# A change to a kernel

A Trainium2 kernel in raw Bass. Each change is traced through the code before it is run; then its result is given, and at the end why.

## The inputs

From the reference program:

~~~python
kernel_name = 'mk_conv_preact_d4_conv_nchw64_r2_9d4c15'
~~~

The reference program's inputs, by name, type and shape:

~~~text
x: float32 [2, 32, 64, 64]
L0_conv_conv_w: float32 [32, 32, 3, 3]
L0_conv_off_w: float32 [18, 32, 3, 3]
L0_conv_off_b: float32 [18]
L0_conv_mask_w: float32 [9, 32, 3, 3]
L0_conv_mask_b: float32 [9]
L0_conv_gamma: float32 [32]
L0_conv_beta: float32 [32]
L1_conv_weight: float32 [32, 32, 1, 1]
L1_conv_alpha_x: float32 []
L1_conv_alpha_w: float32 []
L2_conv_offset_w: float32 [18, 32, 3, 3]
L2_conv_offset_b: float32 [18]
L2_conv_deform_w: float32 [32, 32, 3, 3]
L2_conv_deform_b: float32 [32]
L3_conv_w1: float32 [32, 32]
L3_conv_b1: float32 [32]
L3_conv_w2: float32 [32, 32]
L3_conv_b2: float32 [32]
L3_conv_w3: float32 [32, 32]
L3_conv_b3: float32 [32]
~~~

## The kernel

This version passes the check below. Parts that the changes do not touch are left out, as marked.

~~~python
import concourse.bass as bass
from concourse import mybir
from contextlib import ExitStack
F32 = mybir.dt.float32
BF16 = mybir.dt.bfloat16
I32 = mybir.dt.int32
U32 = mybir.dt.uint32
ALU = mybir.AluOpType
ACT = mybir.ActivationFunctionType
AXIS_X = mybir.AxisListType.X
B, C, H, W = 2, 32, 64, 64
N = H * W
TAPS = 9
P = 128
TILES = N // P
# ... lines 16 to 19 left out
BLK = 512
NBLK = N // BLK
CORNERS = 4
# ... lines 23 to 29 left out
DEFORMS = 2
SLOTS = 4
# ... lines 32 to 35 left out
BAND_PAIRS = BANDS // 2
ROW_SETS = BAND_ROWS // 4
DENSE = 3
GATHERED = (TILES - 4 * DENSE, TILES)
FIRST_OF = (0, GATHERED[0])
STEPS = DENSE * TAPS
TILE_AT = {1 + 5 * i // 4: i for i in range(GATHERED[0])}
PAIRS = TILES // 2
KEY_QUADS = TILES // 4
FIRST_MERGED = 4
MERGED = (PAIRS - FIRST_MERGED) // 2
# ... lines 47 to 50 left out
NONE_SCORED = [0] * 8
FIRST_FILLS = 16
FILLS_BESIDE = [[0, 1, 2], [3, 4, 5], [6, 7, 8], [9, 10], [11, 12], [13, 14], [15], []]
# ... lines 54 to 59 stand in the diff
    with ctx:
        def sb(name, shape, dt=F32):
            return ctx.enter_context(nc.sbuf_tensor(name, shape, dt))
        def sem(name):
            return ctx.enter_context(nc.semaphore(name))
        quad_table = [[nc.dram_tensor(f"quad_table_{d}_{b}", [QPIX, CORNERS * C], F32, kind="Internal").ap()
# ... lines 66 to 70 left out
        x_of = [xs[C * b:C * b + C, :] for b in range(B)]
# ... lines 72 to 75 left out
        far_corners = y_all[:, at:at + 2 * TAPS * CORNERS * C].rearrange("p (b n) -> p b n", b=B)
        at += 2 * TAPS * CORNERS * C
# ... lines 78 to 89 left out
        work = sb("probs_and_weighted", [P, 4 * BLK + CORNERS * TAPS * C])
        keys = [work[:, KEY_QUADS * P * b:KEY_QUADS * P * (b + 1)] for b in range(B)]
        weighted = work[:, 4 * BLK:4 * BLK + CORNERS * TAPS * C]
        tile_data = sb("tile_data", [P, SLOTS * TAPS * CORNERS * C + B * TILES * TAPS * CORNERS])
        gathered = tile_data[:, 0:SLOTS * TAPS * CORNERS * C].rearrange("p (u n) -> p u n", u=SLOTS)
        corner_w = tile_data[:, SLOTS * TAPS * CORNERS * C:].rearrange("p (t k) -> p t k", t=B * TILES)
# ... lines 96 to 100 left out
        band_cols = sb("band_columns", [P, BAND_PAIRS + ROW_SETS])
# ... lines 102 to 104 left out
        row_w = tile_data[:, SLOTS * TAPS * CORNERS * C:]
# ... lines 106 to 111 left out
        minus_x = sb("minus_x", [P, 1])
        row_shift = sb("row_shift", [P, ROWS4 + 1])
        sampled = sb("sampled", [P, 2, TAPS * C])
        vals = sb("vals", [3 * C, 2, 3 * P])
# ... lines 116 to 122 left out
        conv_w_sb = [sb(f"conv_w_{d}", [3 * C, 3, C]) for d in range(DEFORMS)]
        col = sb("columns", [B * C, 3])
# ... lines 125 to 141 left out
        psum = ctx.enter_context(nc.psum_tensor("psum", [P, 8, BLK], F32))
# ... lines 143 to 163 left out
        band_x, band_id = ([y_all[:, (2 * u + k) * chunk:(2 * u + k + 1) * chunk].rearrange("p (t n) -> p t n", t=3)
# ... lines 165 to 186 left out
        convs_turned = sem("convs_turned"); offs_ready = sem("offs_ready"); indexed = sem("indexed")
        rows_turned = sem("rows_turned"); rows_copied = sem("rows_copied")
# ... lines 189 to 210 left out
        band_dist_x = sem("band_dist_x"); band_hat_x = sem("band_hat_x"); band_dist_y = sem("band_dist_y")
        band_hat_y = sem("band_hat_y"); selected = sem("bands_selected"); band_rows = sem("band_rows_done")
        band_prods = sem("band_products"); band_convs = sem("band_convs"); parts_copied = sem("conv_parts_copied")
# ... lines 214 to 220 stand in the diff
        l1w_tanh = sem("l1w_tanh"); l1w_ready = sem("l1w_ready")
        g3_ready = sem("g3_ready"); filled = sem("bank_filled"); high_taken = sem("high_taken"); fill_read = sem("fill_read")
# ... lines 223 to 233 left out
        def lin(n, scale=1, off=0):
            var, step, start = n
            if isinstance(var, int):
                return (var * step + start) * scale + off
            return var * (step * scale) + (start * scale + off)
        def wait(eng, semaphore, value):
            if not isinstance(value, int) or value > 0:
                eng.wait_ge(semaphore, value)
        NORM_0, NORM_BN, NORM_1, NORM_2, NORM_3 = 0, 1, 2, 3, 4
        BOTH = slice(0, B * C)
        IMAGE = [slice(C * b, C * b + C) for b in range(B)]
        def pair_of(i):
            return (i, 1, 0)
        def slot_of(b, pair, u):
            var, step, start = pair
# ... lines 249 to 253 left out
        def tile_no(b, pair, u):
            var, step, start = pair
            return (var, 2 * step, 2 * start + FIRST_OF[b] + u)
# ... lines 257 to 262 left out
        def fill_bank(b, n):
            if isinstance(n, tuple):
                return SAMPLES if b else FREE + 1
            return SAMPLES if b else SCORES + n % 4
# ... lines 267 to 275 left out
        ROW_BANK = 4
        def rows_at(value, size=1):
            return slice(value, value + size) if isinstance(value, int) else bass.ds(value, size)
# ... lines 279 to 284 stand in the diff
            dst = quads[C * q:C * q + C, b, 0:GRID * PITCH].rearrange("p (y x) -> p y x", x=PITCH)
            dst = dst[:, 1 - dy + y0:1 - dy + y1, 1 - dx:1 - dx + W]
            src = x_of[b].rearrange("p (y x) -> p y x", x=W)[:, y0:y1, :]
            n = NORM_2 if d else NORM_0
            scale, bias = norm[IMAGE[b], n, 0:1], norm[IMAGE[b], n, 1:2]
            if on_scalar:
                return op(dst, src, ACT.Identity, scale=scale, bias=bias)
            return op(dst, src, scale, bias, ALU.mult, ALU.add)
# ... lines 293 to 302 left out
        def before(b, j):
# ... lines 304 to 311 left out
        def _(sp):
            for h in range(2):
                for b in range(B):
                    here = slice(N // 2 * h, N // 2 * (h + 1))
                    sp.dma_start(x_of[b][:, here], x[b].rearrange("c h w -> c (h w)")[:, here]).then_inc(x_loaded[h], 16)
# ... lines 317 to 325 left out
            for d, w in enumerate((conv_w, conv2_w)):
                sp.dma_start(conv_w_sb[d][:, :, :], w.rearrange("g p o -> p g o")).then_inc(consts_loaded, 16)
            for j, v in enumerate((gamma, beta)):
                sp.dma_start(col[0:C, j:j + 1], v).then_inc(consts_loaded, 16)
            for b in range(B):
                sp.dma_start(col[IMAGE[b], 2:3], conv2_b).then_inc(consts_loaded, 16)
# ... lines 332 to 357 left out
            def store_rows(b):
                for g0, g1 in ((0, 3), (3, 6), (6, 9)):
                    t0, t1 = 4 * g0, min(4 * g1, QTILES)
                    sp.wait_ge(rows_copied, 9 * b + g1)
# ... lines 362 to 368 left out
            sp.wait_ge(indexed, 1)
            sp.wait_ge(rows_turned, 9)
            sp.wait_ge(bands_turned, BAND_PAIRS)
            for m in range(STEPS // 3):
                if m == 1:
                    store_rows(1)
                    sp.wait_ge(indexed, B)
                    sp.wait_ge(rows_turned, 9 * B)
                if m >= 2:
                    sp.wait_ge(selected, 3 * (m - 1))
                    sp.wait_ge(band_hat_y, 3 * (m - 1))
                for taps, loaded in (((0, 1), first_bands), ((1, 3), bands_loaded[0])) if m == 0 else (((0, 3), bands_loaded[m % 2]),):
                    row, held = C * (4 - DENSE + m // 3) + 6 * (m % 3) + 2 * taps[0], taps[1] - taps[0]
                    for k, dst, from_x in ((0, band_x, 1), (2, band_id, 0), (1, band_y, 0)):
                        src = bass.AP(band_dram[k].tensor, (row + from_x) * BLK, [[0, P], [2 * BLK, held], [1, BLK]])
                        sp.dma_start(dst[m % 2][:, taps[0]:taps[1], :], src).then_inc(loaded, 16)
            for b in range(B):
                sp.wait_ge(x_final, NBLK * (b + 1))
                sp.dma_start(out[b].rearrange("c h w -> c (h w)"), x_of[b]).then_inc(out_stored, 16)
            sp.wait_ge(out_stored, 16 * B)
        @block.gpsimd
        def _(pool):
            steps = [0]
            def const(ins, ready=None):
# ... lines 393 to 395 left out
                if ready is not None:
# ... lines 397 to 434 left out
            for b in range(B):
                const(pool.iota(minus_x[W * b:W * b + W, :], [[0, 1]], base=-1, channel_multiplier=-1,
# ... lines 437 to 448 left out
            for j in range(BANDS):
                const(pool.memset(band_cols[W * (j % 2):W * (j % 2) + W, j // 2:j // 2 + 1], float(j)))
# ... lines 451 to 512 left out
        def _(v):
# ... lines 514 to 558 left out
            def indices(b):
# ... lines 560 to 563 left out
                mine = slice(FIRST_OF[b], FIRST_OF[b] + GATHERED[b])
                held = GATHERED[b] * TAPS
                cw = corner_w[:, mine, :].rearrange("p t (k y x) -> p (t k) y x", k=TAPS, y=2)
# ... lines 567 to 570 left out
                ff = whole.rearrange("p (t k c) -> p t k c", t=TILES, c=2)[:, 0:GATHERED[b]]
                v.scalar_tensor_tensor(index_f[:, mine, :], ff[:, :, :, 0], float(PITCH), ff[:, :, :, 1],
                                       ALU.mult, ALU.add).then_inc(indexed, 1)
                v.wait_ge(indexed, b + 1)
# ... lines 575 to 616 left out
            def weigh_rows(n, b, ky):
                v.wait_ge(rows_mixed, lin(n, 3, ky + 1))
                if ky == 0:
                    wait(v, halved[b] if b else l0_samples[b], lin(n))
                at = lin(n, 1, TILES * b)
                out4 = MIXED[b].rearrange("p (j k c) -> p k j c", j=ROWS4, c=C)[:, 3 * ky:3 * ky + 3]
                v.tensor_tensor(
                    out4, psum[:, mix_bank(b, ky), 0:TAP3].rearrange("p (k j c) -> p k j c", k=3, c=C),
                    corner_w[:, rows_at(at), 3 * ROWS4 * ky:3 * ROWS4 * (ky + 1)]
                    .rearrange("p a (k j) -> p (a k) j", j=ROWS4)[:, :, :, None].to_broadcast([P, 3, ROWS4, C]),
                    ALU.mult).then_inc(weighed[b], 1)
            def halve_rows(n, b):
                v.wait_ge(weighed[b], lin(n, 3, 3))
                out2 = MIXED[b][:, 0:HALF]
                if b:
                    wait(v, l0_sample_turned[b], lin(n, 1, -1))
                    out2 = halves_1[:, n[2] % 2, :, :].rearrange("p h n -> p (h n)")
                v.tensor_tensor(out2, MIXED[b][:, 0:HALF], MIXED[b][:, HALF:2 * HALF], ALU.add).then_inc(halved[b], 1)
            def sample_rows(n, b):
                v.wait_ge(halved[b], lin(n, 1, 1))
                wait(v, l0_sample_turned[b], lin(n))
# ... lines 638 to 646 left out
            def far_setup():
# ... lines 648 to 656 left out
                for b in range(B):
# ... lines 658 to 672 left out
                    cw = corner_w[:, mine, :].rearrange("p t (k y x) -> p (t k) y x", k=TAPS, y=2)
# ... lines 674 to 682 left out
            def far_pair(n):
                for b in range(B):
                    v.wait_ge(far_gathers[b], lin(n, 16 * TAPS, 16 * TAPS))
                for b in range(B):
                    at = lin(n, 1, TILES * b + 1)
                    last = v.tensor_copy(index_u[:, b, :], index_f[:, rows_at(at), :].rearrange("p a k -> p (a k)"))
                last.then_inc(far_index, 1)
                for b in range(B):
                    v.wait_ge(rows_mixed, lin(n, 3, 3))
                    wait(v, halved[b] if b else l0_samples[b], lin(n))
                    at = lin(n, 1, TILES * b)
                    v.tensor_tensor(
                        MIXED[b].rearrange("p (q k c) -> p k q c", q=CORNERS, c=C),
                        far_corners[:, b, :].rearrange("p (k q c) -> p k q c", k=TAPS, q=CORNERS),
                        corner_w[:, rows_at(at), :].rearrange("p a (k q) -> p (a k) q", q=CORNERS)
                        [:, :, :, None].to_broadcast([P, TAPS, CORNERS, C]), ALU.mult).then_inc(weighed[b], 3)
# ... lines 699 to 701 left out
            def l0_group_stats(g):
                var, stp, start = g
                v.wait_ge(l0_outs_read, lin(g, 4, 4))
                v.bn_stats(conv_stats[:, :, :].rearrange("p j k -> p (j k)")[:, rows_at(lin(g, 6), 6)],
                           g2[:, rows_at(lin(g, BLK), BLK)]).then_inc(conv_stat, 1)
            def sample_l0():
# ... lines 708 to 715 left out
                with v.If(near == 0):
# ... lines 717 to 719 left out
                    with v.Fori(1, GROUPS) as g:
                        for t in range(4):
# ... lines 722 to 733 stand in the diff
                half = 2 * TAPS * C
                v.tensor_tensor(weighted[:, 0:half], weighted[:, 0:half], weighted[:, half:2 * half], ALU.add)\
                    .then_inc(tile_steps, 1)
                v.wait_ge(tile_steps, lin(n, 2, 2))
# ... lines 738 to 750 stand in the diff
                v.wait_ge(outs, lin(tile_no(b, pair, u), 1, 1))
# ... lines 752 to 758 stand in the diff
                v.wait_ge(outs_read, lin((var, stp, start + FIRST_OF[b] // 4), 4, 4))
                kept = stats[IMAGE[b], :, :].rearrange("p j k -> p (j k)")
                v.bn_stats(kept[:, rows_at(lin(j, 6), 6)], x_of[b][:, rows_at(lin(j, BLK), BLK)])\
# ... lines 762 to 786 left out
            def select_bands(n):
                v.wait_ge(band_hat_x, n + 1)
                v.wait_ge(*((bands_loaded[n // 3 % 2], 48 * (n // 6 + 1)) if n else (first_bands, 48)))
                if n >= 2:
# ... lines 791 to 797 stand in the diff
                v.wait_ge(band_rows, ROW_SETS * n + m + 1)
                v.wait_ge(band_hat_y, n + 1)
                if n:
                    v.wait_ge(band_convs, n)
                v.tensor_tensor(band_prod[:, m, :], psum[:, m, :], hat_y[n % 2][:, m, :], ALU.mult).then_inc(band_prods, 1)
            def finish_dense(i):
                v.wait_ge(parts_added, i + 1)
                j = NBLK - DENSE + i
                here = slice(BLK * j, BLK * j + BLK)
                v.scalar_tensor_tensor(x_of[0][:, here], psum[0:C, ADDED_BANK, :], col[0:C, 2:3], x_of[0][:, here],
                                       ALU.add, ALU.add).then_inc(dense_read, 1)
                v.wait_ge(dense_read, i + 1)
# ... lines 810 to 815 stand in the diff
                    tile = TILE_AT.get(n)
                    if n + 1 < STEPS:
                        select_bands(n + 1)
# ... lines 819 to 823 left out
                    if n == 5:
                        v.memset(nm_parts[:, :, :, :], 0.0)
                        v.memset(ones_h[:, :], 1.0)
                        v.tensor_copy(w_rep[:, :, :, :], w123_sb[:, 0:2 * C].rearrange("p (k c) -> p k c", k=2)
# ... lines 828 to 840 stand in the diff
                finish_dense(DENSE - 1)
            def add_relu():
                for q in range(4):
                    here = slice(N // 4 * q, N // 4 * (q + 1))
                    v.wait_ge(bn_out, q + 1)
                    v.tensor_tensor(xs[:, here], xs[:, here], ys[:, here], ALU.add).then_inc(relu_added, 1)
# ... lines 847 to 852 left out
            def l1_normed():
# ... lines 854 to 856 left out
                for b in range(B):
                    for q in range(4):
                        last = v.tensor_scalar(l1_normed_q[C * q:C * q + C, b, :], x_of[b][:, N // 4 * q:N // 4 * (q + 1)],
                                               norm[IMAGE[b], NORM_1, 0:1], norm[IMAGE[b], NORM_1, 1:2],
# ... lines 861 to 866 left out
            def l1_add_out():
                done = []
                for h in range(2):
                    v.wait_ge(l1_mm, B + h + 1)
                    for q in range(4):
                        j = 2 * q + h
                        here = slice(BLK * j, BLK * j + BLK)
                        v.tensor_tensor(xs[:, here], xs[:, here], psum[0:B * C, j, :], ALU.add).then_inc(l1_added, 1)
# ... lines 875 to 880 left out
            def l3_variance():
                v.wait_ge(finished_stat, NBLK)
                v.bn_aggr(mv[IMAGE[0], NORM_3, 0:2], stats[IMAGE[0], 0:NBLK, :]).then_inc(var_ready, 1)
            def l3_normed():
                n, rows = NORM_3, IMAGE[0]
# ... lines 886 to 891 left out
                v.tensor_scalar(g2[0:C, :], x_of[0], norm[rows, n, 0:1], norm[rows, n, 1:2], ALU.mult, ALU.add)\
                    .then_inc(g3_ready, 1)
            def read_fill(b, n, block=None):
                kind, at = ("q", None) if block is not None else fill_kind(n)
                if block is None:
                    block = (0, 0, at)
                lo = lin(block, BLK)
                here = slice(lo, lo + BLK) if isinstance(lo, int) else bass.ds(lo, BLK)
                fills = n if isinstance(n, tuple) else (0, 0, n + FILLS * b)
                bank = psum[:, fill_bank(b, n), :]
                if kind in "qk":
# ... lines 903 to 905 left out
                    dst = (qa if kind == "q" else ka)[b][:, here]
# ... lines 907 to 918 left out
            def prepare_image_1(j, s):
                n, rows = NORM_3 + 1, IMAGE[1]
# ... lines 921 to 943 left out
            def negated(b, j):
                q = queries(b, j)
                v.wait_ge(maxed, lin(q, MAXIMA, MAXIMA))
                wait(v, nm_mm, lin(q))
# ... lines 948 to 960 left out
            def sum_part(b, j, k):
                q = queries(b, j)
                total, inverse, quotient = att_sum[:, 0, :], att_sum[0:C, 1, :], att_sum[IMAGE[b], 2, :]
# ... lines 964 to 973 left out
                else:
                    v.wait_ge(sum_steps, lin(q, SUM_STEPS, 6))
                    at = lin(j, BLK)
                    here = slice(at, at + BLK) if isinstance(at, int) else bass.ds(at, BLK)
                    v.tensor_tensor(x_of[b][:, here], x_of[b][:, here], quotient, ALU.add).then_inc(x_final, 1)
            def take_queries(b, j):
                if isinstance(j[0], int) and j[2] == 0:
                    v.wait_ge(fill_read, FILLS * b + NBLK + 1)
                wait(v, scored, lin(queries(b, j), 2 * KEY_QUADS))
                at = lin(j, BLK)
                here = slice(at, at + BLK) if isinstance(at, int) else bass.ds(at, BLK)
                v.tensor_copy(q_now, q_rep[b][:, here]).then_inc(q_ready, 1)
            def attend(b, j, first=False, last=False, tiles=False, prepare=None, ahead=False):
# ... lines 987 to 994 left out
                for s in range(KEY_QUADS):
                    if prepare is not None:
# ... lines 997 to 999 left out
                    if tiles and s % 2 == 0:
                        weight_corners(1, *merged_pair(j, s // 2))
                        sum_corners(1, *merged_pair(j, s // 2))
# ... lines 1003 to 1007 left out
                    if s and not first:
                        sum_part(*before(b, j), s - 1)
                    if ahead and s == (3 if b else KEY_QUADS - 1):
                        read_fill(b, fill_ahead(b, j), (var, stp, start + 2))
                    if tiles and s == KEY_QUADS - 1:
                        finish(1, *merged_pair(j, 3))
                        finished_block_stats(1, (var, stp, start + FIRST_MERGED // 2))
            def attention(b):
                v.wait_ge(residuals, 1 + 4 * b)
                if b == 0:
                    assert MERGED == NBLK - 2
                    attend(b, (0, 0, 0), first=True, tiles=True, ahead=True)
                    with v.Fori(1, MERGED) as j:
                        attend(b, (j, 1, 0), tiles=True, ahead=True)
# ... lines 1022 to 1025 left out
                else:
                    read_fill(1, FIRST_FILLS - 1)
                    attend(b, (0, 0, 0), ahead=True)
                    with v.Fori(1, NBLK - 2) as j:
                        attend(b, (j, 1, 0), ahead=True)
# ... lines 1031 to 1051 left out
            for b in range(B):
                last = v.tensor_copy(stats[0:C, NBLK * b:NBLK * b + NBLK, :], conv_stats[IMAGE[b], :, :])
            step(last)
            normalise(NORM_BN, IMAGE[0], stats[0:C, :, :], (col[0:C, 0:1], col[0:C, 1:2]))
            for b in range(B):
                last = v.tensor_copy(bn_affine[IMAGE[b], :], norm[0:C, NORM_BN, :])
# ... lines 1058 to 1076 left out
                    place_bands()
            dense_and_tiles()
            first = (0, 0, 0)
# ... lines 1080 to 1086 stand in the diff
                else:
                    finish(1, pair_of((t - 1) // 2), (t - 1) % 2)
                    fills, chunks = beside_tile(t - 1)
# ... lines 1090 to 1096 left out
            finish(1, pair_of(FIRST_MERGED - 1), 1)
# ... lines 1098 to 1101 left out
        def _(act):
            act.preload_act_table(ACT.Sqrt)
            act.wait_ge(consts_made, 1)
            def deviation(n, rows):
                act.wait_ge(var_ready, n + 1)
                act.activation(mv[rows, n, 2:3], mv[rows, n, 1:2], ACT.Sqrt, bias=eps[rows, :]).then_inc(dev_ready, 1)
# ... lines 1108 to 1115 left out
            def copy_offsets(b):
                for h in range(2):
                    act.wait_ge(convs, 2 * b + h + 1)
                    act.activation(flat_0[:, b, h, :], psum[:, 2 * b + h, :], ACT.Identity).then_inc(convs_copied, 1)
                    if b == 1 and h == 0:
                        copy_bands()
            def copy_offsets_0(b, h):
                act.wait_ge(l0_convs, 2 * b + h + 1)
                act.activation(flat_0[:, b, h, :], psum[:, 2 * b + h, :], ACT.Identity).then_inc(l0_copied, 1)
# ... lines 1125 to 1128 left out
            def copy_image():
                act.wait_ge(img_turned, B)
                for m in range(2):
                    act.activation(img_t[:, 2 * C + BLK * m:2 * C + BLK * (m + 1)], psum[:, 4 + m, :], ACT.Identity)\
                        .then_inc(img_ready, 1)
            def hats_y(b):
                mine = slice(TILES * TAPS * b, TILES * TAPS * (b + 1))
                act.wait_ge(in_rows_ready, b + 1)
                act.activation(in_rows_off[:, mine], in_rows[:, mine], ACT.Abs, bias=row_shift[:, 4:5])\
                    .then_inc(off_rows_ready, 1)
                for j in range(ROWS4):
                    last = act.activation(row_dist[:, mine, j], in_rows[:, mine], ACT.Abs, bias=row_shift[:, j:j + 1])
# ... lines 1141 to 1145 left out
                act.activation(flat, flat, ACT.Relu, scale=-1.0, bias=ones[:, 0:1]).then_inc(hats_y_ready, 1)
            def distances_x(n):
# ... lines 1148 to 1151 left out
                act.activation(hat_x[:, u, :, :], pos_bc[:, m % 2, :, P * u:P * u + P], ACT.Abs, bias=minus_x[:, :])\
                    .then_inc(dist_x, 1)
            def hats_x(n):
                act.wait_ge(dist_x, n + 1)
                flat = hat_x[:, n % 2, :, :].rearrange("p k n -> p (k n)")
                act.activation(flat, flat, ACT.Relu, scale=-1.0, bias=ones[:, 0:1]).then_inc(hat_x_ready, 1)
            def take_vals(n, b):
                act.wait_ge(l0_sample_turned[b], n + 1)
                act.activation(vals[:, b, :], psum[0:3 * C, TURN_BANK[b], 0:TAP3], ACT.Identity).then_inc(l0_vals[b], 1)
            def take_outs(n):
                act.wait_ge(l0_outs, n + 1)
                act.activation(g2[:, P * n:P * n + P], psum[0:B * C, OUT_BANK, TAP3:TAP3 + P], ACT.Identity)\
                    .then_inc(l0_outs_read, 1)
            def sample_l0():
                act.preload_act_table(ACT.Abs)
# ... lines 1167 to 1173 left out
            def rows(b):
                if b:
                    act.wait_ge(rows_stored[1][b - 1], 48)
                for g in range(9):
                    act.wait_ge(rows_turned, 9 * b + g + 1)
# ... lines 1179 to 1189 stand in the diff
                    width = BAND_ROWS * C
                    halves = [(slice(0, P), width)] if j < BAND_PAIRS - 1 else \
                        [(slice(0, W), width), (slice(W, P), width - 2 * C)]
                    for part_of, width in halves:
                        last = act.activation(band_img[part_of, j, 0:width], psum[part_of, TURNED_BANK + j, 0:width],
                                              ACT.Identity)
                    last.then_inc(bands_copied, 1)
# ... lines 1197 to 1204 stand in the diff
                        act.wait_ge(band_prods, ROW_SETS * (y - 1))
                    for m in range(ROW_SETS):
                        last = act.activation(hat_y[y % 2][:, m, :], band_y[y // 3 % 2][:, y % 3, :], ACT.Abs,
                                              bias=band_cols[:, BAND_PAIRS + m:BAND_PAIRS + m + 1])
                    last.then_inc(band_dist_y, 1)
                if x < STEPS:
                    act.wait_ge(band_dist_x, x + 1)
                    act.activation(across, across, ACT.Relu, scale=-1.0, bias=ones[:, 0:1]).then_inc(band_hat_x, 1)
                if 0 <= y < STEPS:
                    act.wait_ge(band_dist_y, y + 1)
                    down = hat_y[y % 2].rearrange("p m n -> p (m n)")
                    act.activation(down, down, ACT.Relu, scale=-1.0, bias=ones[:, 0:1]).then_inc(band_hat_y, 1)
            def copy_parts(i):
                act.wait_ge(band_convs, TAPS * (i + 1))
# ... lines 1219 to 1231 stand in the diff
            def l1_tanh_and_sign(b):
                act.wait_ge(l1_g, b + 1)
                act.activation(l1_tanh_q[:, b, :], l1_normed_q[:, b, :], ACT.Tanh, scale=alpha[:, 0:1])
                act.activation(l1_sign_q[:, b, :], l1_normed_q[:, b, :], ACT.Sign).then_inc(l1_tanh, 1)
            def take_fill(b, n, block=None):
                kind, at = ("q", None) if block is not None else fill_kind(n)
                if kind not in "qk":
                    return
                if block is None:
                    block = (0, 0, at)
                lo = lin(block, BLK)
                here = slice(lo, lo + BLK) if isinstance(lo, int) else bass.ds(lo, BLK)
# ... lines 1244 to 1246 left out
                if kind == "q":
                    act.activation(q_rep[b][:, here], bank, ACT.Identity)
                act.activation((qa if kind == "q" else ka)[b][:, here], bank, ACT.Identity).then_inc(high_taken, 1)
            def l3_residual():
                act.wait_ge(g3_ready, 1)
                act.activation(x_of[0], x_of[0], ACT.Identity, scale=one_more[IMAGE[0], :],
                               bias=norm[IMAGE[0], NORM_3, 1:2]).then_inc(residuals, 1)
            def prepare_image_1(j, s):
                n, rows = NORM_3 + 1, IMAGE[1]
                if (j, s) == (NBLK - 2, 0):
                    deviation(n, rows)
                for k in range(4):
                    quarter = slice(N // 4 * k, N // 4 * (k + 1))
                    if (j, s) == (NBLK - 2, 1 + k // 2):
                        act.wait_ge(norm_ready, n + 1)
                        act.wait_ge(filled, FILLS)
                        act.activation(g2[0:C, quarter], x_of[1][:, quarter], ACT.Identity, scale=norm[rows, n, 0:1],
                                       bias=norm[rows, n, 1:2]).then_inc(g3_ready, 1)
                if (j, s) in FILL_AT:
                    take_fill(1, FILL_AT.index((j, s)))
                if j == NBLK - 1 and 3 <= s < 7:
                    quarter = slice(N // 4 * (s - 3), N // 4 * (s - 2))
                    act.wait_ge(g3_ready, 5)
                    act.activation(x_of[1][:, quarter], x_of[1][:, quarter], ACT.Identity, scale=one_more[rows, :],
                                   bias=norm[rows, n, 1:2]).then_inc(residuals, 1)
            def copy_sums(b, j):
                var, stp, start = j
                act.wait_ge(summed, lin((var, stp, start + NBLK * b), KEY_QUADS, KEY_QUADS))
                act.activation(att_halves[:, 0, :], psum[0:2 * C, SUMS, :], ACT.Identity)
                act.activation(att_halves[:, 1, :], psum[2 * C:4 * C, SUMS, :], ACT.Identity).then_inc(sums_copied, 1)
            def maxima_row(b, j):
                var, stp, start = j
                act.wait_ge(nm_mm, lin((var, stp, start + NBLK * b), 1, 1))
                act.activation(nm_row[:, :], psum[:, FREE, :], ACT.Identity).then_inc(nm_rows, 1)
            def attend(b, j, first=False, last=False, tiles=False, prepare=None, ahead=False):
                var, stp, start = j
                for s in range(KEY_QUADS):
                    n = (var, KEY_QUADS * stp, KEY_QUADS * (start + NBLK * b) + s)
                    wait(act, summed, lin(n, 1, -1))
# ... lines 1286 to 1290 left out
                    if s == 0 and not first:
                        copy_sums(*before(b, j))
                    if ahead and s == (2 if b else KEY_QUADS - 1):
# ... lines 1294 to 1296 left out
                    if prepare is not None:
# ... lines 1298 to 1300 left out
            def attention(b):
                if b == 0:
                    act.preload_act_table(ACT.Exp)
                    attend(b, (0, 0, 0), first=True, tiles=True, ahead=True)
                    with act.Fori(1, MERGED) as j:
                        attend(b, (j, 1, 0), tiles=True, ahead=True)
                    for j in range(MERGED, NBLK):
                        attend(b, (0, 0, j), last=j == NBLK - 1, prepare=lambda s, j=j: prepare_image_1(j, s))
                else:
                    take_fill(1, FIRST_FILLS - 1)
                    attend(b, (0, 0, 0), ahead=True)
                    with act.Fori(1, NBLK - 2) as j:
                        attend(b, (j, 1, 0), ahead=True)
# ... lines 1314 to 1332 left out
            deviation(NORM_BN, IMAGE[0])
# ... lines 1334 to 1336 left out
            for q in range(4):
                here = slice(N // 4 * q, N // 4 * (q + 1))
                act.activation(ys[:, here], g2[:, here], ACT.Relu, scale=bn_affine[:, 0:1], bias=bn_affine[:, 1:2])\
# ... lines 1340 to 1344 left out
            for b in range(B):
                copy_offsets(b)
                rows(b)
# ... lines 1348 to 1354 stand in the diff
                    l3_residual()
            maxima_row(0, (0, 0, 0))
            attention(0)
            attention(1)
        @block.tensor
        def _(pe):
# ... lines 1361 to 1384 left out
            def turn_image(b):
                picked = ident[:, :].rearrange("p (q c) -> p q c", q=CORNERS)[:, 0:CORNERS:2, :]
# ... lines 1387 to 1427 left out
            def convolve_0(n):
                for b in range(B):
                    pe.wait_ge(l0_vals[b], n + 1)
                for g in range(3):
                    for b in range(B):
                        last = pe.matmul(psum[C * b:C * b + C, OUT_BANK, TAP3:TAP3 + P], conv_w_sb[0][:, g, :],
                                         vals[:, b, P * g:P * g + P], start=g == 0, stop=g == 2)
# ... lines 1435 to 1462 left out
            def rows(b):
                if b:
                    pe.wait_ge(bands_copied, BAND_PAIRS)
                for g in range(9):
                    wait(pe, rows_copied, 9 * b + g - 3)
# ... lines 1468 to 1471 left out
            def turn(b, pair, u):
                n = tile_no(b, pair, u)
                pe.wait_ge(samples, lin(n, 1, 1))
                wait(pe, outs_read, lin(n))
                for g in range(3):
                    last = pe.transpose(psum[0:3 * C, SAMPLES, P * g:P * g + P],
                                        sampled[:, u, 3 * C * g:3 * C * g + 3 * C], ident[:, :])
# ... lines 1479 to 1487 stand in the diff
                by_corner = ident[:, :].rearrange("p (q c) -> p q c", q=CORNERS)
                pe.wait_ge(rows_copied, 9)
                for j in range(BAND_PAIRS):
                    for band in (2 * j, 2 * j + 1):
                        part_of = slice(W * (band % 2), W * (band % 2) + W)
                        for r in range(0, BAND_ROWS, 2):
# ... lines 1494 to 1497 left out
                            last = pe.matmul(psum[part_of, TURNED_BANK + j, C * r:C * r + 2 * C]
                                             .rearrange("p (q c) -> p q c", q=2), quads[:, 0, at:at + W],
                                             by_corner[:, 0:CORNERS:2, :], start=True, stop=True)
                    last.then_inc(bands_turned, 1)
            def mix_bands(n, m):
                if m == 0:
                    pe.wait_ge(selected, n + 1)
# ... lines 1505 to 1523 left out
            def dense_and_tiles():
# ... lines 1525 to 1528 left out
                before = None
                for n in range(STEPS):
# ... lines 1531 to 1534 left out
                    if before is not None:
                        turn(0, pair_of(before // 2), before % 2)
                    mix_bands(n, 2)
                    if before is not None:
                        convolve(0, pair_of(before // 2), before % 2)
                    if n % TAPS == 0 and n:
                        add_parts(n // TAPS - 1)
                    before = TILE_AT.get(n)
                convolve_bands(STEPS - 1)
                add_parts(DENSE - 1)
            def l1_products(b, k):
# ... lines 1546 to 1548 left out
                for h in range(2):
                    here = slice(BLK * h, BLK * h + BLK)
                    for q in range(4):
                        mine = slice(C * q, C * q + C)
                        last = pe.matmul(psum[IMAGE[b], 2 * q + h, :], l1_sb[mine, k, :], src[mine, b, here],
# ... lines 1554 to 1556 left out
            def fill(b, n, block=None):
                kind, at = ("q", None) if block is not None else fill_kind(n)
                if block is None:
# ... lines 1560 to 1566 left out
                if kind in "qk":
                    lo = lin(block, BLK)
                    here = slice(lo, lo + BLK) if isinstance(lo, int) else bass.ds(lo, BLK)
                    last = pe.matmul(psum[:, bank, :], w_rep[:, 0 if kind == "q" else 1, :, :].rearrange("p r c -> p (r c)"),
                                     g2[0:C + 1, here], start=True, stop=True)
# ... lines 1572 to 1583 left out
            def prepare_image_1(j, s):
                if (j, s) in FILL_AT:
                    n = FILL_AT.index((j, s))
                    if n == 0:
                        pe.wait_ge(outs_read, sum(GATHERED))
# ... lines 1589 to 1591 left out
            def score_chunks(b, j, chunks):
                var, stp, start = j
                n = (var, stp * MAXIMA, (start + NBLK * b) * MAXIMA)
                for c in chunks:
                    wait(pe, maxed, lin(n, 1, c - 1))
# ... lines 1597 to 1619 left out
            def attend(b, j, first=False, last=False, tiles=False, prepare=None, ahead=False):
# ... lines 1621 to 1628 left out
                for s in range(KEY_QUADS):
                    n = (var, KEY_QUADS * stp, KEY_QUADS * (start + NBLK * b) + s)
                    wait(pe, probs_ready, lin(n, 2))
# ... lines 1632 to 1650 left out
                    earlier = (b, j, s - 1) if s else (*before(b, j), KEY_QUADS - 1)
# ... lines 1652 to 1659 left out
                    if s == 1:
                        wait(pe, sums_copied, lin((var, stp, start + NBLK * b)))
# ... lines 1662 to 1712 left out
            pe.wait_ge(rows_copied, 9 * B)
# ... lines 1714 to 1760 left out
~~~

## The check

Each version is built for the chip and then run in the instruction-level simulator with its race detector on. The run must end, and the outputs must be finite and agree with the reference within bounds. A version can fail by a data race, a semaphore race, a deadlock, NaN or inf, wrong values, a read of memory that it has not written, or a refusal by the build. The simulator fills memory that was never written with NaN and refuses most reads of bytes that still belong to an earlier tile.

## Change 1, to the kernel above

~~~diff
--- before.py
+++ after.py
@@ -54,6 +54,7 @@
 SCORED_BESIDE = [0, 0, 0, 4, 8, 8, 12, 0]
 FILLS = FIRST_FILLS + NBLK - 2
 SCORES, SUMS, FREE, SAMPLES = 0, 4, 5, 7
+HATS = 5
 def build(nc, x, off_w, off_b, conv_w, gamma, beta, l1_w, l1_ax, l1_aw, off2_w, off2_b, conv2_w, conv2_b,
           w123, b123, out):
     ctx = ExitStack()
@@ -214,7 +215,7 @@
         parts_added = sem("conv_parts_added"); dense_read = sem("dense_read")
         gathers = [sem(f"gathers_{u}") for u in range(SLOTS)]
         tile_steps = sem("tile_steps"); samples = sem("samples_ready"); turned = sem("samples_turned")
-        vals_ready = sem("vals_ready"); outs = sem("outs_done"); outs_read = sem("outs_read")
+        vals_and_weights = sem("vals_and_weights_ready"); first_weights = sem("first_weights_taken"); outs = sem("outs_done"); outs_read = sem("outs_read")
         bn_out = sem("bn_out")
         l1_g = sem("l1_g"); l1_signs = sem("l1_signs"); l1_tanh = sem("l1_tanh"); l1_mm = sem("l1_mm")
         block_stat = sem("block_stats"); relu_added = sem("relu_added"); l1_added = sem("l1_added"); finished_stat = sem("finished_stats")
@@ -279,6 +280,7 @@
         def merged_pair(j, t):
             var, step, start = j
             return (var, 2 * step, 2 * start + FIRST_MERGED + t // 2), t % 2
+        tile_weights = psum[:, SAMPLES, 3 * P:3 * P + TAPS * CORNERS]
         QUADS_READY = (5, 4)
         def quad_write(op, q, d, b, on_scalar=False, y0=0, y1=H):
             dy, dx = q // 2, q % 2
@@ -722,12 +724,12 @@
                             far_pair((g, 4, t))
                         l0_group_stats((g, 1, -1))
                 l0_group_stats((0, 0, GROUPS - 1))
-            def corner_products(n, cols, corners_of):
+            def corner_products(n, weights, corners_of):
                 wait(v, samples, lin(n))
                 v.tensor_tensor(
                     weighted[:, :].rearrange("p (q k c) -> p k q c", q=CORNERS, c=C),
                     corners_of.rearrange("p (k q c) -> p k q c", k=TAPS, q=CORNERS),
-                    corner_w[:, rows_at(cols), :].rearrange("p a (k q) -> p (a k) q", q=CORNERS)
+                    weights.rearrange("p (k q) -> p k q", q=CORNERS)
                     [:, :, :, None].to_broadcast([P, TAPS, CORNERS, C]), ALU.mult).then_inc(tile_steps, 1)
             def corner_sums(n, u):
                 v.wait_ge(tile_steps, lin(n, 2, 1))
@@ -738,13 +740,16 @@
                 wait(v, turned, lin(n, 1, -1))
                 v.tensor_tensor(sampled[:, u, :], weighted[:, 0:half // 2], weighted[:, half // 2:half], ALU.add)\
                     .then_inc(samples, 1)
-            def weight_corners(b, pair, u):
+            def weight_corners(b, pair, u, copied=True):
                 var, stp, start = pair
                 slot, turn = slot_of(b, pair, u)
                 v.wait_ge(gathers[slot], lin(turn, 16 * TAPS, 16 * TAPS))
                 own = lin((var, 2 * stp, 2 * start + FIRST_OF[b] + u))
                 v.tensor_copy(index_u[:, slot, :], index_f[:, rows_at(own + SLOTS), :].rearrange("p a k -> p (a k)"))
-                corner_products(tile_no(b, pair, u), own, gathered[:, slot, :])
+                if copied:
+                    wait(v, vals_and_weights, lin(tile_no(b, pair, u)))
+                corner_products(tile_no(b, pair, u), tile_weights if copied else
+                                corner_w[:, own, :], gathered[:, slot, :])
             def sum_corners(b, pair, u):
                 corner_sums(tile_no(b, pair, u), u)
             def finish(b, pair, u):
@@ -752,7 +757,7 @@
                 var, stp, start = pair
                 at = lin((var, 2 * stp, 2 * start + u), P)
                 here = slice(at, at + P) if isinstance(at, int) else bass.ds(at, P)
-                v.scalar_tensor_tensor(x_of[b][:, here], psum[IMAGE[b], SAMPLES, 3 * P:4 * P], col[IMAGE[b], 2:3], x_of[b][:, here],
+                v.scalar_tensor_tensor(x_of[b][:, here], psum[IMAGE[b], SAMPLES, 0:P], col[IMAGE[b], 2:3], x_of[b][:, here],
                                        ALU.add, ALU.add).then_inc(outs_read, 1)
             def finished_block_stats(b, j):
                 var, stp, start = j
@@ -791,7 +796,7 @@
                     v.wait_ge(band_rows, ROW_SETS * (n - 1))
                 for j in range(BAND_PAIRS):
                     last = v.scalar_tensor_tensor(band_sel[:, n % 2, j, :], band_id[n // 3 % 2][:, n % 3, :],
-                                                  band_cols[:, j:j + 1], band_x[n // 3 % 2][:, n % 3, :],
+                                                  band_cols[:, j:j + 1], psum[:, HATS + n % 2, :],
                                                   ALU.is_equal, ALU.mult)
                 last.then_inc(selected, 1)
             def weigh_bands(n, m):
@@ -810,6 +815,7 @@
                 kept = stats[IMAGE[0], :, :].rearrange("p j k -> p (j k)")
                 v.bn_stats(kept[:, 6 * j:6 * j + 6], x_of[0][:, here]).then_inc(finished_stat, 1)
             def dense_and_tiles():
+                v.wait_ge(first_weights, 1)
                 select_bands(0)
                 before = None
                 for n in range(STEPS):
@@ -828,13 +834,13 @@
                                       [:, :, None, :].to_broadcast([C + 1, 2, 4, C])).then_inc(weights_spread, 1)
                     for m in range(ROW_SETS):
                         weigh_bands(n, m)
-                    if tile is not None:
-                        weight_corners(0, pair_of(tile // 2), tile % 2)
-                        sum_corners(0, pair_of(tile // 2), tile % 2)
                     if before is not None:
                         finish(0, pair_of(before // 2), before % 2)
                         if before % 4 == 3:
                             finished_block_stats(0, (0, 0, before // 4))
+                    if tile is not None:
+                        weight_corners(0, pair_of(tile // 2), tile % 2)
+                        sum_corners(0, pair_of(tile // 2), tile % 2)
                     if n % TAPS == 1 and n > TAPS:
                         finish_dense(n // TAPS - 1)
                     before = tile
@@ -1080,7 +1086,7 @@
             for t in range(2 * FIRST_MERGED):
                 if t == 0:
                     l3_variance()
-                weight_corners(1, pair_of(t // 2), t % 2)
+                weight_corners(1, pair_of(t // 2), t % 2, copied=False)
                 sum_corners(1, pair_of(t // 2), t % 2)
                 if t == 0:
                     l3_normed()
@@ -1179,11 +1185,15 @@
                     m = min(4, QTILES - 4 * g)
                     act.activation(quad_rows[:, 4 * g:4 * g + m, :].rearrange("p t e -> p (t e)"),
                                    psum[:, ROW_BANK + (9 * b + g) % 4, 0:m * P], ACT.Identity).then_inc(rows_copied, 1)
-            def tile(b, pair, u):
+            def take_weights(n):
+                return act.activation(tile_weights, corner_w[:, rows_at(n), :].rearrange("p a k -> p (a k)"), ACT.Identity)
+            def tile(b, pair, u, ahead=True):
                 n = tile_no(b, pair, u)
                 act.wait_ge(turned, lin(n, 1, 1))
-                act.activation(vals[:, u, :], psum[0:3 * C, SAMPLES, 0:3 * P], ACT.Identity)\
-                    .then_inc(vals_ready, 1)
+                last = act.activation(vals[:, u, :], psum[0:3 * C, SAMPLES, 0:3 * P], ACT.Identity)
+                if ahead:
+                    last = take_weights(lin(n, 1, 1))
+                last.then_inc(vals_and_weights, 1)
             def copy_bands():
                 for j in range(BAND_PAIRS):
                     act.wait_ge(bands_turned, j + 1)
@@ -1197,8 +1207,10 @@
             def hats_of_bands(x, y):
                 if x < STEPS:
                     act.wait_ge(*((bands_loaded[x // 3 % 2], 48 * (x // 6 + 1)) if x else (first_bands, 48)))
-                    across = band_x[x // 3 % 2][:, x % 3, :]
-                    act.activation(across, across, ACT.Abs, bias=minus_x[:, :]).then_inc(band_dist_x, 1)
+                    if x >= 2:
+                        act.wait_ge(selected, x - 1)
+                    across = psum[:, HATS + x % 2, :]
+                    act.activation(across, band_x[x // 3 % 2][:, x % 3, :], ACT.Abs, bias=minus_x[:, :]).then_inc(band_dist_x, 1)
                 if 0 <= y < STEPS:
                     act.wait_ge(*((bands_loaded[y // 3 % 2], 48 * (y // 6 + 1)) if y else (first_bands, 48)))
                     if y >= 2:
@@ -1219,13 +1231,16 @@
                 act.activation(conv_parts, psum[0:3 * C, PARTS_BANK, :], ACT.Identity).then_inc(parts_copied, 1)
             def dense_and_tiles():
                 act.preload_act_table(ACT.Abs)
+                act.wait_ge(rows_copied, 9 * B)
                 hats_of_bands(0, -1)
                 hats_of_bands(1, 0)
+                act.wait_ge(indexed, B)
+                take_weights(0).then_inc(first_weights, 1)
                 for n in range(STEPS):
                     hats_of_bands(n + 2, n + 1)
                     if TILE_AT.get(n - 1) is not None:
                         before = TILE_AT[n - 1]
-                        tile(0, pair_of(before // 2), before % 2)
+                        tile(0, pair_of(before // 2), before % 2, ahead=before + 1 < GATHERED[0])
                     if n % TAPS == 0 and n:
                         copy_parts(n // TAPS - 1)
                 copy_parts(DENSE - 1)
@@ -1348,7 +1363,7 @@
             dense_and_tiles()
             deviation(NORM_3, IMAGE[0])
             for t in range(2 * FIRST_MERGED):
-                tile(1, pair_of(t // 2), t % 2)
+                tile(1, pair_of(t // 2), t % 2, ahead=t == 2 * FIRST_MERGED - 1)
                 for n in beside_tile(t)[0]:
                     take_fill(0, n)
                 if t == 3:
@@ -1479,9 +1494,9 @@
                 last.then_inc(turned, 1)
             def convolve(b, pair, u):
                 n = tile_no(b, pair, u)
-                pe.wait_ge(vals_ready, lin(n, 1, 1))
+                pe.wait_ge(vals_and_weights, lin(n, 1, 1))
                 for g in range(3):
-                    last = pe.matmul(psum[IMAGE[b], SAMPLES, 3 * P:4 * P], conv_w_sb[1][:, g, :],
+                    last = pe.matmul(psum[IMAGE[b], SAMPLES, 0:P], conv_w_sb[1][:, g, :],
                                      vals[:, u, P * g:P * g + P], start=g == 0, stop=g == 2)
                 last.then_inc(outs, 1)
             def turn_bands():
~~~

### Trace

**Step 1. The hunks in order.**
- `HATS = 5` names PSUM banks 5 and 6.
- `vals_ready` becomes `vals_and_weights`, and `first_weights` is new.
- `tile_weights` is bank 7 (`SAMPLES`), columns 384 to 419, on 128 partitions.
- `corner_products` takes a weights operand instead of a column number.
- `weight_corners` gets `copied`. It waits on `vals_and_weights` and reads bank 7, or it reads `corner_w`.
- `finish` and `convolve` move the convolution output from columns 384:512 to 0:128 of bank 7.
- `select_bands` reads the x hat from bank 5 + n%2.
- VectorE's dense loop waits on `first_weights` and puts `finish` before `weight_corners`.
- The first eight image 1 tiles use `copied=False`.
- ScalarE gets `take_weights`, `tile(..., ahead)`, hats in PSUM with a wait on `selected`, and waits on `rows_copied` and `indexed`.

**Step 2. Tile numbers.** `GATHERED = (20, 32)` and `FIRST_OF = (0, 20)`. `tile_no` gives 2*pair + FIRST_OF[b] + u, and `own` gives the same number, so image 0 has tiles 0..19 and image 1 has 20..51. `take_weights(lin(n, 1, 1))` after tile n therefore copies the row that tile n+1 formerly read. For tiles 20..27, `corner_w[:, own, :]` has an integer `own`, since `pair_of` gets an integer, so it is [P, 36] and `"p (k q) -> p k q"` gives [P, 9, 4]. The broadcast shape [P, 9, 4, 32] is as before.

**Step 3. Who supplies each tile's weights?**
- Tile 0: `wait(v, vals_and_weights, 0)` is skipped. The supplier is `take_weights(0).then_inc(first_weights, 1)`, and VectorE waits for it at the head of its dense loop.
- Tile 10: the wait is for 10. The tenth increment comes from `tile` for tile 9, whose last activation copied row 10.
- Tile 19: supplied by tile 18, as 18+1 < 20. Tile 19 itself has `ahead` false, and `last` is then the vals copy, so the count still rises to 20.
- Tiles 20..27 read SBUF. Their ScalarE trips raise the count to 28, and t=7 (tile 27) copies row 28.
- Tile 28 waits for 28.
- Tile 51 copies row 52, if its call uses the default. That index is inside 64 rows and the result is never consumed. Earlier rows code uses `TILES * b + n` up to 63, so the row lies in a region that phase addresses.

**Step 4. Is row 0 of `corner_w` complete when ScalarE reads it?** `act.wait_ge(indexed, B)` follows the `index_f` instruction of both images. `cw` is set up above that instruction, but the lines that fill it are left out. Nothing printed shows a later write to `corner_w` in that phase.

**Step 5. Bank 7 among three engines.** The Trainium skill's PSUM page says that two engines on the same bank and quadrant at once is an error, even at disjoint columns. One cycle for tile n:
- VectorE reads weights n, waits on `tile_steps`, and raises `samples` to n+1.
- TensorE's `turn` waits for `samples` n+1 and `outs_read` n, then writes columns 0:384.
- ScalarE waits for `turned` n+1, reads 0:384, writes 384:420, and raises `vals_and_weights`.
- TensorE's `convolve` waits for that and writes 0:128, where ScalarE's read has ended.
- VectorE's `finish` waits for `outs` n+1.

Could VectorE read weights n+1 while `convolve` n writes? Its own wait is met before `convolve` ends, so the order must come from `finish` n. In the dense loop `finish(before)` now stands ahead of `weight_corners(tile)`. `TILE_AT` runs 1:0, 2:1, 3:2, 4:3, 6:4. At n=2 tile 0 finishes, then tile 1 weighs. At n=5 tile 3 finishes with no new tile. At n=6 `before` is None and tile 4 weighs with everything finished. The swap closes the dense loop.

**Step 6. The same question in `attend`.** Tile 28 follows `finish(1, pair_of(FIRST_MERGED - 1), 1)`, so `convolve` 27 is over. Across trips, `finish(1, *merged_pair(j, 3))` at s=7 precedes the next s=0. Inside a trip, the `finish` calls for the first three tiles are in omitted lines, either 997 to 999 (ahead of the weighing) or 1003 to 1007 (after it). Their position is not printed, and no fault can be rested on it; it remains the largest doubt.

**Step 7. Does `first_mm` damage the weights?** `convolve` g=0 has `start` and clears bank 7's bits in the quadrant it writes. The PSUM page says bits are cleared and data kept, and bytes the matmul does not write stay readable. Columns 384:420 are outside 0:128. The three matmuls form one group, with no other group open between them.

**Step 8. Banks 5 and 6.** Abs writes `psum[:, HATS + x % 2, :]`, then Relu works in place after `band_dist_x`. Band x's read is `select_bands(x)`, which waits for `band_hat_x` x+1. Reuse: x=2 waits for `selected` 1, so select 0 has ended; x=14 waits for 13, so select 12 has ended; x=26 waits for 25, so select 24 has ended. Before the first hat, `rows_copied` 18 retires the row banks 4..7. Dense rows use banks m below `ROW_SETS`. `PARTS_BANK` and `ADDED_BANK` are defined in omitted lines and cannot be placed here.

**Step 9. Operand rules.** `select_bands` has `band_id` and the pointer scalar in SBUF and one tensor in PSUM. `corner_products` pairs SBUF `gathered` with PSUM weights. `finish` pairs PSUM with SBUF. One PSUM tensor input each is allowed. ScalarE's outputs are fp32: 512 words fill one 2 KiB bank, and 36 words end at 420.

**Step 10. Do the new waits close a cycle?** The ScalarE prologue needs `first_bands`, `bands_loaded[0]` at 48 and `indexed` 2. The SP loads for m=0 wait for nothing of the dense loop, and `hats_of_bands(1, 0)` has no `selected` wait. So `first_weights` comes. In ScalarE trip n, `hats_of_bands(n + 2, n + 1)` needs `selected` n+1, which is select n, at the head of VectorE trip n-1; that needs hat n from ScalarE trip n-2. In trip 10, VectorE's `finish` of the tile from trip 9 needs `convolve` in TensorE trip 10, after ScalarE's `tile` in trip 10. That `tile` needs `turned`, and so samples made in VectorE trip 9. The next weighing in trip 10 comes after all of these. At the end, hats past `STEPS` are skipped. No cycle appears.

**Step 11. `band_x` reloads.** SP reloads half m%2 after `selected` 3(m-1). Select x follows the ScalarE Abs that read `band_x`, so that wait still covers the read.

**Step 12. Weighing.** No printed line yields a fault. The riskiest new access is VectorE's read of `tile_weights` beside TensorE's `convolve` in bank 7; in the dense loop it is closed by `finish(0, pair_of(before // 2), before % 2)` placed before `weight_corners`. The remaining doubts are the unseen `finish` position in `attend` and the unseen bank constants; if either were wrong, a bank conflict would be met first. The forecast is a pass.

Verdict before the run: it passes the check (chance of passing: 77 in 100).

### Result

The version passed the check. It also gave the right result on a Trainium2 chip.

## Why change 1 passed

A near version failed with a data race:

~~~text
PsumBankConflict: PSUM bank conflict (core 0): DVE READ(psum) and the earlier PE WRITE(psum) both use PSUM bank 7, partitions 0-31, and nothing orders them: the earlier instruction is PE instruction #1487 and engine DVE is only synchronized with PE instructions through #1484.
Prior Instruction I-7691 :  PE Matmult out=[dt.float32@psum_set+3584:[[4096, 32], [1, 128]]] in=[dt.float32@vals_set+256:[[768, 96], [1, 128]], dt.float32@conv_w_1_set+64:[[96, 96], [1, 32]]] start_tensor_calc=False stop_tensor_calc=True tile_size=(128, 32) tile_position=(0, 0)  update:S[outs_done]++1
[cut]
~~~

From that version to this one (the hunks that bear on the fault; 4 others are left out):

~~~diff
--- before.py
+++ after.py
@@ -725,11 +725,10 @@
                         l0_group_stats((g, 1, -1))
                 l0_group_stats((0, 0, GROUPS - 1))
-            def corner_products(n, corners_of):
+            def corner_products(n, weights, corners_of):
                 wait(v, samples, lin(n))
-                v.wait_ge(vals_and_weights, lin(n, 1, 1))
                 v.tensor_tensor(
                     weighted[:, :].rearrange("p (q k c) -> p k q c", q=CORNERS, c=C),
                     corners_of.rearrange("p (k q c) -> p k q c", k=TAPS, q=CORNERS),
-                    tile_weights.rearrange("p (k q) -> p k q", q=CORNERS)
+                    weights.rearrange("p (k q) -> p k q", q=CORNERS)
                     [:, :, :, None].to_broadcast([P, TAPS, CORNERS, C]), ALU.mult).then_inc(tile_steps, 1)
             def corner_sums(n, u):
@@ -748,5 +747,8 @@
                 own = lin((var, 2 * stp, 2 * start + FIRST_OF[b] + u))
                 v.tensor_copy(index_u[:, slot, :], index_f[:, rows_at(own + SLOTS), :].rearrange("p a k -> p (a k)"))
-                corner_products(tile_no(b, pair, u), gathered[:, slot, :])
+                if copied:
+                    wait(v, vals_and_weights, lin(tile_no(b, pair, u)))
+                corner_products(tile_no(b, pair, u), tile_weights if copied else
+                                corner_w[:, own, :], gathered[:, slot, :])
             def sum_corners(b, pair, u):
                 corner_sums(tile_no(b, pair, u), u)
@@ -832,11 +835,11 @@
                     for m in range(ROW_SETS):
                         weigh_bands(n, m)
-                    if tile is not None:
-                        weight_corners(0, pair_of(tile // 2), tile % 2)
-                        sum_corners(0, pair_of(tile // 2), tile % 2)
                     if before is not None:
                         finish(0, pair_of(before // 2), before % 2)
                         if before % 4 == 3:
                             finished_block_stats(0, (0, 0, before // 4))
+                    if tile is not None:
+                        weight_corners(0, pair_of(tile // 2), tile % 2)
+                        sum_corners(0, pair_of(tile // 2), tile % 2)
                     if n % TAPS == 1 and n > TAPS:
                         finish_dense(n // TAPS - 1)
@@ -1084,5 +1087,5 @@
                 if t == 0:
                     l3_variance()
-                weight_corners(1, pair_of(t // 2), t % 2)
+                weight_corners(1, pair_of(t // 2), t % 2, copied=False)
                 sum_corners(1, pair_of(t // 2), t % 2)
                 if t == 0:
@@ -1184,11 +1187,12 @@
                                    psum[:, ROW_BANK + (9 * b + g) % 4, 0:m * P], ACT.Identity).then_inc(rows_copied, 1)
             def take_weights(n):
-                act.activation(tile_weights, corner_w[:, rows_at(n), :].rearrange("p a k -> p (a k)"), ACT.Identity)\
-                    .then_inc(vals_and_weights, 1)
-            def tile(b, pair, u):
+                return act.activation(tile_weights, corner_w[:, rows_at(n), :].rearrange("p a k -> p (a k)"), ACT.Identity)
+            def tile(b, pair, u, ahead=True):
                 n = tile_no(b, pair, u)
                 act.wait_ge(turned, lin(n, 1, 1))
-                act.activation(vals[:, u, :], psum[0:3 * C, SAMPLES, 0:3 * P], ACT.Identity)
-                take_weights(lin(n, 1, 1))
+                last = act.activation(vals[:, u, :], psum[0:3 * C, SAMPLES, 0:3 * P], ACT.Identity)
+                if ahead:
+                    last = take_weights(lin(n, 1, 1))
+                last.then_inc(vals_and_weights, 1)
             def copy_bands():
                 for j in range(BAND_PAIRS):
@@ -1360,5 +1364,5 @@
             deviation(NORM_3, IMAGE[0])
             for t in range(2 * FIRST_MERGED):
-                tile(1, pair_of(t // 2), t % 2)
+                tile(1, pair_of(t // 2), t % 2, ahead=t == 2 * FIRST_MERGED - 1)
                 for n in beside_tile(t)[0]:
                     take_fill(0, n)
@@ -1491,5 +1495,5 @@
             def convolve(b, pair, u):
                 n = tile_no(b, pair, u)
-                pe.wait_ge(vals_and_weights, lin(n, 1, 2))
+                pe.wait_ge(vals_and_weights, lin(n, 1, 1))
                 for g in range(3):
                     last = pe.matmul(psum[IMAGE[b], SAMPLES, 0:P], conv_w_sb[1][:, g, :],
~~~

The weak place is bank 7. VectorE now reads `tile_weights` there, and TensorE's `convolve` writes columns 0:128 of the same bank. Disjoint columns do not help: the PSUM page counts any two engines on one bank and quadrant at the same time as a collision.

In the near version `corner_products` for tile n+1 waited for `vals_and_weights` n+2. `convolve` for tile n waited for the same value, `lin(n, 1, 2)`. One ScalarE increment freed both, and in the dense loop `weight_corners` stood before `finish`, so nothing ordered them.

The message fits. It names a VectorE read against the `stop` matmul on `conv_w_1_set`, at offset 3584 (7 × 512, bank 7 column 0), partitions 0-31 (image 0), which updates `outs_done`. The read is likely `corner_products`, since `finish` waits for `outs`; the message does not name it.

Now `finish(0, pair_of(before // 2), before % 2)` comes first, and its `v.wait_ge(outs, ...)` keeps the next weighing behind `convolve`. Of the first eight image 1 tiles, all but the first (tile 19 finishes in the dense loop) still weigh before the earlier tile's `finish`, but `copied=False` makes all eight read `corner_w` in SBUF, and `ahead` writes no weights except after the eighth. For the merged tiles the inner `finish` calls are left out.

The trace in hindsight. The forecast was right. Step 5 decided it: the swapped `finish` orders `convolve` before the next weighing in the dense loop.

Step 10 is false at "The next weighing in trip 10": `TILE_AT` maps 9 to tile 7 and 11 to tile 8, so trip 10 weighs nothing. Its finding of no cycle is unaffected.

Steps 3 and 2 supplied the second protection, `copied=False` for tiles 20..27, though no step tied it to the bank conflict.

Step 4 rested on left-out writers of `corner_w`, step 6 on left-out `finish` calls in `attend`, and step 8 on the left-out `PARTS_BANK` and `ADDED_BANK`. The pass shows that no fault was detected at these places; the separate chip run gave the right result.

To carry over. When an operand moves into a PSUM bank that TensorE also writes, check that the reader waits for the matmul's completion or the matmul for the reader's, since a wait on the producer's increment that also releases the matmul leaves the two accesses unordered, even at disjoint columns.
